# A change to a kernel

A Trainium2 kernel in raw Bass. Each change is traced through the code before it is run; then its result is given, and at the end why.

## The inputs

From the reference program:

~~~python
kernel_name = 'mk_adj_preln_d2_adj_r2_fe60d5'
~~~

The reference program's inputs, by name, type and shape:

~~~text
x: float32 [64, 128, 128]
adj: float32 [128, 128]
L0_gnn_W: float32 [128, 384]
L1_gnn_Wg0: float32 [128, 128]
L1_gnn_bg0: float32 [128]
L1_gnn_Wg1: float32 [128, 128]
L1_gnn_bg1: float32 [128]
L1_gnn_Wih: float32 [4, 512, 128]
L1_gnn_Whh: float32 [4, 512, 128]
L1_gnn_bih: float32 [4, 512]
L1_gnn_bhh: float32 [4, 512]
~~~

## The kernel

This version passes the check below. Parts that the changes do not touch are left out, as marked.

~~~python
from contextlib import ExitStack
import concourse.bass as bass
from concourse import mybir
F32 = mybir.dt.float32
F32R = mybir.dt.float32r
BF16 = mybir.dt.bfloat16
ALU = mybir.AluOpType
ACT = mybir.ActivationFunctionType
AX_X = mybir.AxisListType.X
ds = bass.ds
LN_EPS = 1e-5
MASKED = -1e30
BANK = 512
MAX_SKIP = 4
def gnn_block(
    nc: bass.Bass,
    x: bass.AP,
    adj: bass.AP,
    W_qkv: bass.AP,
    Wg0: bass.AP,
    bg0: bass.AP,
    Wg1: bass.AP,
# ... lines 23 to 28 left out
):
    B, N, D = x.shape
    P = 128
    assert N == P and D == P
    HEADS = 4
    HD = D // HEADS
    SCALE = float(HD) ** -0.5
    GB = BANK // N
    GROUPS = B // GB
    GT = GB * N
    GATES = 4
    SIDE = 4
    STAGES = []
    first = 0
    for p, cb in ((1, 4), (2, 8), (3, 8), (4, 16)):
        rounds = B // cb // SIDE
        STAGES.append((p, cb, rounds, first))
        first += rounds * SIDE * p
    ITEMS = first
    with ExitStack() as ctx:
        def sb(name, shape, dt=F32):
            return ctx.enter_context(nc.sbuf_tensor(name, shape, dt))
        def sem(name):
            return ctx.enter_context(nc.semaphore(name))
        X = sb("X", [P, B, D])
        H_hi = sb("H_hi", [P, B * N], F32R)
        H_lo = sb("H_lo", [P, B * N], F32R)
        W_hi = sb("W_hi", [P, 2, MAX_SKIP, GATES * P], F32R)
        W_lo = sb("W_lo", [P, 2, MAX_SKIP, GATES * P], F32R)
# ... lines 58 to 64 left out
        bg_rows = sb("bg_rows", [1, 2, D])
        bg_f = sb("bg_f", [1, 2, GB, D])
        bg_hi = sb("bg_hi", [1, 2, GB, D], F32R)
        bg_lo = sb("bg_lo", [1, 2, GB, D], F32R)
        ones_row = sb("ones_row", [1, P], F32R)
        ones_f = sb("ones_f", [1, P])
        bias_rows = sb("bias_rows", [2 * MAX_SKIP * GATES, P])
        bias_2 = sb("bias_2", [P, 2 * MAX_SKIP * GATES])
        bias = sb("bias", [P, MAX_SKIP * GATES])
# ... lines 74 to 80 left out
        released = sb("released", [P, 2])
        rmax = sb("rmax", [P, HEADS * GB])
        rec = sb("rec", [P, GB * HEADS])
        S_hi = sb("S_hi", [P, SIDE, BANK], F32R)
        S_lo = sb("S_lo", [P, SIDE, BANK], F32R)
        arena = sb("arena", [P, 21 * BANK + 2 * GB * HEADS])
        at = [0]
        def take(n):
            v = arena[:, at[0]:at[0] + n]
            at[0] += n
            return v
# ... lines 92 to 104 left out
        C = MAX_SKIP * GATES
        wst = [X[:, B - 2 * C:B - C, :], X[:, B - C:B, :]]
        EARLY = (B - 2 * C) // GB
        at[0] = 0
        sig_i = take(2 * BANK).rearrange("p (s n) -> p s n", s=2)
        tanh_g = take(2 * BANK).rearrange("p (s n) -> p s n", s=2)
        sig_f = take(2 * BANK).rearrange("p (s n) -> p s n", s=2)
        sig_o = take(SIDE * BANK).rearrange("p (s n) -> p s n", s=SIDE)
        cell = take(SIDE * BANK).rearrange("p (s n) -> p s n", s=SIDE)
        ig = take(2 * BANK).rearrange("p (s n) -> p s n", s=2)
        tanh_c = take(2 * BANK).rearrange("p (s n) -> p s n", s=2)
        h_f = take(2 * BANK).rearrange("p (s n) -> p s n", s=2)
        at[0] = 0
        h_out = take(2 * BANK).rearrange("p (s n) -> p s n", s=2)
        assert at[0] <= 21 * BANK
        ps = ctx.enter_context(nc.psum_tensor("ps", [P, 8, BANK], F32))
        psS = ps[:, 0:HEADS, :]
        psA = ps[:, 4, :]
        psB = ps[:, 5, :]
# ... lines 124 to 130 left out
        bg_copied = sem("bg_copied")
        bg_hi_ready = sem("bg_hi_ready")
        bg_ready = sem("bg_ready")
# ... lines 134 to 178 left out
        H_ready = sem("H_ready")
        gate_sums = sem("gate_sums")
        gate_acts = sem("gate_acts")
        ig_ready = sem("ig_ready")
        fc_ready = sem("fc_ready")
        cells = sem("cells")
        tanhs = sem("tanhs")
        h_f_ready = sem("h_f_ready")
        s_hi_ready = sem("s_hi_ready")
        steps = sem("steps")
        h_sum = sem("h_sum")
        hT_out = sem("hT_out")
        out_ready = sem("out_ready")
        out_stored = sem("out_stored")
        block = ctx.enter_context(nc.Block())
        def tokens(T, chunk, p, cb, t):
            v = T[:, ds(chunk * (cb * N), cb * N)].rearrange("k (b n) -> k b n", n=N)
            return v[:, :, 0:N // p * p].rearrange("k b (w q) -> k b w q", q=p)[:, :, :, t]
        def width(p, cb):
            return cb * (N // p)
        class Step:
            def __init__(self, k, at=None):
                at = k if at is None else at
                self.k, self.par, self.at = k, at % 2, at
                self.front, self.mid, self.back = at < GROUPS, 1 <= at <= GROUPS, 2 <= at
                self.next1, self.next2 = at + 1 < GROUPS, at + 2 < GROUPS
                self.prep = at == 1
        def pipeline(eng, iteration):
            iteration(Step(0))
            iteration(Step(1))
            iteration(Step(2))
            iteration(Step(3))
            with eng.Fori(0, (GROUPS - 6) // 2) as r:
                iteration(Step(r * 2 + 4, 4))
                iteration(Step(r * 2 + 5, 5))
            for k in range(GROUPS - 2, GROUPS + 2):
                iteration(Step(k))
        @block.sync
        def _(sp):
            def load(g):
                sp.dma_start(X[:, ds(g * GB, GB), :],
                             x[ds(g * GB, GB), :, :].rearrange("b n d -> n b d")).then_inc(x_loaded, 16)
            load(0)
            sp.dma_start(adj_sb[:], adj).then_inc(w_loaded, 16)
            sp.dma_start(bg_rows[:, 0, :], bg0.rearrange("(a n) -> a n", a=1)).then_inc(bg_loaded, 16)
            sp.dma_start(bg_rows[:, 1, :], bg1.rearrange("(a n) -> a n", a=1)).then_inc(bg_loaded, 16)
            sp.wait_ge(x_loaded, 16)
            load(1)
            sp.dma_start(wst[0], Wih.rearrange("p (c j) i -> j (p c) i", j=P)).then_inc(lstm_w_loaded, 16)
            sp.dma_start(wst[1], Whh.rearrange("p (c j) i -> j (p c) i", j=P)).then_inc(lstm_w_loaded, 16)
            with sp.Fori(2, EARLY) as g:
                sp.wait_ge(x_loaded, g * 16)
                load(g)
            sp.wait_ge(wT_done, 2 * MAX_SKIP)
            with sp.Fori(EARLY, GROUPS) as g:
                sp.wait_ge(x_loaded, g * 16)
                load(g)
            with sp.Fori(0, GROUPS) as g:
                sp.wait_ge(out_ready, g + 1)
                sp.dma_start(out[ds(g * GB, GB), :, :].rearrange("b n d -> n b d"),
                             X[:, ds(g * GB, GB), :]).then_inc(out_stored, 16)
            sp.wait_ge(out_stored, 16 * GROUPS)
        @block.gpsimd
        def _(pool):
            g_ = nc.gpsimd
            g_.memset(minus_half[:], -0.5)
            g_.memset(eps[:], LN_EPS)
            g_.memset(ident[:], 0.0)
            g_.memset(v_sb[:, :, :, :, HD:HD + 1], 1.0).then_inc(pool_chain, 1)
            pool.wait_ge(pool_chain, 1)
            g_.affine_select(out=ident[:], in_=ident[:], compare_op=ALU.not_equal, fill=1.0, base=0,
                             pattern=[[-1, P]], channel_multiplier=1).then_inc(pool_chain, 1)
            pool.wait_ge(pool_chain, 2)
            g_.tensor_copy(ident_bf[:], ident[:]).then_inc(consts, 1)
            def rsqrt(layer, g, var, ve, done):
                pool.wait_ge(var, g + 1)
                g_.tensor_tensor(veps[:, layer, :], mv[:, layer, :, 1], eps[:], ALU.add).then_inc(ve, 1)
                pool.wait_ge(ve, g + 1)
                g_.tensor_tensor(rstd[:, layer, :], veps[:, layer, :], minus_half[:], ALU.pow).then_inc(done, 1)
            rsqrt(0, 0, var1, veps1, rstd1)
            rsqrt(0, 1, var1, veps1, rstd1)
            def iteration(s):
                if s.next2:
                    rsqrt(0, s.k + 2, var1, veps1, rstd1)
                if s.mid:
                    rsqrt(1, s.k - 1, var2, veps2, rstd2)
            pipeline(pool, iteration)
            done = 0
            for p, cb, rounds, first in STAGES:
                n_cols = width(p, cb)
                if p == 1:
                    continue
                with pool.Fori(0, rounds) as r:
                    for t in range(1, p):
                        for c in range(SIDE):
                            n = r * (SIDE * p) + (first + t * SIDE + c)
                            pool.wait_ge(gate_acts, n * 4 + (8 + 2))
                            pool.wait_ge(cells, n + 1)
                            g_.tensor_tensor(ig[:, c % 2, 0:n_cols], sig_i[:, c % 2, 0:n_cols],
                                             tanh_g[:, c % 2, 0:n_cols], ALU.mult).then_inc(ig_ready, 1)
        @block.scalar
        def _(act):
# ... lines 281 to 286 left out
            def exp(s, half):
                act.wait_ge(shifted, s.k * 2 - 1 + half)
                part = prob[:, 2 * half * GT:2 * (half + 1) * GT]
                a_.activation(part, part, ACT.Exp, scale=SCALE).then_inc(exp_ready, 1)
            def read_probT(s, half):
                act.wait_ge(probT_done, s.k * 2 - 1 + half)
                a_.activation(probT[:, 2 * half:2 * half + 2, :], psS[:, 2 * half:2 * half + 2, :], ACT.Copy)\
                    .then_inc(probT_ready, 1)
# ... lines 295 to 340 left out
            act.wait_ge(x2_ready, GROUPS)
            a_.activation(sig_i[:, 0, 0:1], bias[:, 0:1], ACT.Sigmoid).then_inc(gate_acts, 8)
            for p, cb, rounds, first in STAGES:
                n_cols = width(p, cb)
                with act.Fori(0, rounds) as r:
                    def gates(t, c):
                        n = r * (SIDE * p) + (first + t * SIDE + c)
                        for j, (gate, func, to) in enumerate((
                                (0, ACT.Sigmoid, sig_i[:, c % 2, 0:n_cols]), (2, ACT.Tanh, tanh_g[:, c % 2, 0:n_cols]),
                                (1, ACT.Sigmoid, sig_f[:, c % 2, 0:n_cols]), (3, ACT.Sigmoid, sig_o[:, c, 0:n_cols]))):
                            if t == 0 and gate == 1:
                                continue
                            if j == 0:
                                act.wait_ge(cells, n + 1)
                            if j == 3:
                                act.wait_ge(h_f_ready, n + 1)
                            act.wait_ge(gate_sums, n * 4 + (j + 1))
                            a_.activation(to, ps[:, 4 * (c % 2) + j, 0:n_cols], func,
                                          bias=bias[:, GATES * (p - 1) + gate:GATES * (p - 1) + gate + 1])\
                                .then_inc(gate_acts, 2 if t == 0 and j == 1 else 1)
                    def tanh(t, c):
                        n = r * (SIDE * p) + (first + t * SIDE + c)
                        act.wait_ge(cells, n + (2 + 1))
                        act.wait_ge(h_f_ready, n + 3)
                        a_.activation(tanh_c[:, c % 2, 0:n_cols], cell[:, c, 0:n_cols], ACT.Tanh).then_inc(tanhs, 1)
                    order = [(t, c) for t in range(p) for c in range(SIDE)]
                    for m, item in enumerate(order):
                        gates(*item)
                        if m:
                            tanh(*order[m - 1])
                    tanh(*order[-1])
        @block.tensor
        def _(pe):
            mm = nc.tensor.matmul
            def transposed(to, src, n=GB):
                for b in range(n):
                    last = nc.tensor.transpose(to[:, b * P:(b + 1) * P], src[:, b, :], ident[:])
                return last
# ... lines 379 to 382 left out
            def graph_linear(layer, hT_in):
                bias_of = lambda part: part[:, layer, :, :].rearrange("a b d -> a (b d)")
                mm(psB, ones_row[:], bias_of(bg_hi), start=True, stop=False)
                mm(psB, ones_row[:], bias_of(bg_lo), start=False, stop=False)
                for b in range(GB):
                    l = mm(psB[:, b * D:(b + 1) * D], hT_in[:, b * N:(b + 1) * N], wg[:, layer, :],
                           start=False, stop=b == GB - 1)
                return l
            def graph_mix():
                for b in range(GB):
                    l = mm(psA[:, b * N:(b + 1) * N], y_sb[:, b, :], adjT[:], start=True, stop=True)
                return l
            def transpose_prob(s, half):
                pe.wait_ge(exp_ready, s.k * 2 - 1 + half)
                pv = prob.rearrange("p (h b n) -> p h b n", h=HEADS, b=GB)
                for h in (2 * half, 2 * half + 1):
                    l = transposed(psS[:, h, :], pv[:, h, :, :])
                l.then_inc(probT_done, 1)
            def attend(s, half):
                pe.wait_ge(probT_ready, s.k * 2 - 1 + half)
                for b in range(GB):
                    for h in (2 * half, 2 * half + 1):
                        o = (b % 2) * HEADS + h
                        l = mm(psO[:, b // 2, o * (HD + 1):(o + 1) * (HD + 1)], probT[:, h, b * N:(b + 1) * N],
                               v_sb[:, 1 - s.par, b, h, :], start=True, stop=True)
                return l
            def put_mask(heads):
                for h in heads:
                    mm(psS[:, h, :].rearrange("p (b n) -> p b n", n=N), ident_bf[:],
                       mask[:].unsqueeze(1).to_broadcast([P, GB, N]), start=True, stop=False)
# ... lines 413 to 487 left out
            for s, (p, cb, rounds, first) in enumerate(STAGES):
                n_cols = width(p, cb)
                if p == 1:
                    pe.wait_ge(H_ready, GROUPS)
                with pe.Fori(0, rounds) as r:
                    for t in range(p):
                        for c in range(SIDE):
                            n = r * (SIDE * p) + (first + t * SIDE + c)
                            chunk = r * SIDE + c
                            if t:
                                pe.wait_ge(steps, n - 3)
                            elif p > 1:
                                p0, cb0, rounds0, first0 = STAGES[s - 1]
                                ratio = cb // cb0
                                lastc = ratio * c + ratio - 1
                                whole, part = lastc // SIDE, lastc % SIDE
                                pe.wait_ge(steps, r * (ratio * SIDE * p0)
                                           + (first0 + whole * SIDE * p0 + (p0 - 1) * SIDE + part + 1))
                            x_hi, x_lo = tokens(H_hi, chunk, p, cb, t), tokens(H_lo, chunk, p, cb, t)
                            for j, gate in enumerate((0, 2, 1, 3)):
                                if t == 0 and gate == 1:
                                    continue
                                pe.wait_ge(gate_acts, n * 4 + (j + 1))
                                to = ps[:, 4 * (c % 2) + j, 0:n_cols]
                                to3 = to.rearrange("k (b w) -> k b w", b=cb)
                                wi = slice(gate * P, (gate + 1) * P)
                                terms = [(to3, W_hi[:, 0, p - 1, wi], x_hi), (to3, W_hi[:, 0, p - 1, wi], x_lo),
                                         (to3, W_lo[:, 0, p - 1, wi], x_hi)]
                                if t:
                                    s_hi, s_lo = S_hi[:, c, 0:n_cols], S_lo[:, c, 0:n_cols]
                                    terms += [(to, W_hi[:, 1, p - 1, wi], s_hi), (to, W_hi[:, 1, p - 1, wi], s_lo),
                                              (to, W_lo[:, 1, p - 1, wi], s_hi)]
                                for m, (o, w, v) in enumerate(terms):
                                    l = mm(o, w, v, start=m == 0, stop=m == len(terms) - 1)
                                l.then_inc(gate_sums, 2 if t == 0 and j == 1 else 1)
            with pe.Fori(0, GROUPS // 2) as r:
                for u in range(2):
                    pe.wait_ge(h_sum, r * 2 + (u + 1))
                    transposed(ps[:, u, :], h_out[:, u, :].rearrange("p (b n) -> p b n", b=GB)).then_inc(hT_out, 1)
        @block.vector
        def _(dve):
            v_ = nc.vector
            def moments(layer, g, stats_ready, var):
                for b in range(GB):
                    l = v_.bn_stats(stats[:, layer, b, :], X[:, ds(g * GB + b, 1), :].rearrange("p a d -> p (a d)"))
                l.then_inc(stats_ready, 1)
                dve.wait_ge(stats_ready, g + 1)
                v_.memset(pause[:], 0.0)
                for b in range(GB):
                    l = v_.bn_aggr(mv[:, layer, b, :], stats[:, layer, b, :])
                l.then_inc(var, 1)
            def normalize(layer, g, to, rstd_ready, ready):
                dve.wait_ge(rstd_ready, g + 1)
                for b in range(GB):
                    l = v_.tensor_scalar(to[:, b, :], X[:, ds(g * GB + b, 1), :].rearrange("p a d -> p (a d)"),
                                         mv[:, layer, b, 0:1], rstd[:, layer, b:b + 1], ALU.subtract, ALU.mult)
                l.then_inc(ready, 1)
# ... lines 545 to 551 left out
            v_.memset(ones_f[:], 1.0).then_inc(bg_copied, 1)
# ... lines 553 to 559 left out
            v_.tensor_copy(bg_f[:], bg_rows[:].unsqueeze(2).to_broadcast([1, 2, GB, D])).then_inc(bg_copied, 1)
            dve.wait_ge(bg_copied, 2)
            v_.tensor_copy(ones_row[:], ones_f[:])
            v_.tensor_copy(bg_hi[:], bg_f[:]).then_inc(bg_hi_ready, 1)
            dve.wait_ge(bg_hi_ready, 1)
            v_.tensor_tensor(bg_lo[:], bg_f[:], bg_hi[:].bitcast(F32), ALU.subtract).then_inc(bg_ready, 1)
# ... lines 566 to 568 left out
            def shift(s, half):
                part = slice(2 * half * GB, 2 * (half + 1) * GB)
                v_.tensor_reduce(rmax[:, part], s3[:, part, :], AX_X, ALU.max).then_inc(max_ready, 1)
                dve.wait_ge(max_ready, s.k * 2 - 1 + half)
                v_.tensor_tensor(prob.rearrange("p (c n) -> p c n", n=N)[:, part, :], s3[:, part, :],
                                 rmax[:, part].unsqueeze(2).to_broadcast([P, 2 * GB, N]), ALU.subtract)\
                    .then_inc(shifted, 1)
# ... lines 576 to 613 left out
            v_.memset(released[:, 1:2], 0.0).then_inc(h_f_ready, 4)
            later = 0
            for p, cb, rounds, first in STAGES:
                n_cols = width(p, cb)
                with dve.Fori(0, rounds) as r:
                    def cell_part(t, c):
                        n = r * (SIDE * p) + (first + t * SIDE + c)
                        dve.wait_ge(gate_acts, n * 4 + (8 + 2 if t == 0 else 8 + 3))
                        if t == 0:
                            v_.tensor_tensor(cell[:, c, 0:n_cols], sig_i[:, c % 2, 0:n_cols],
                                             tanh_g[:, c % 2, 0:n_cols], ALU.mult).then_inc(cells, 1)
                            return
                        m = r * (SIDE * (p - 1)) + (later + (t - 1) * SIDE + c + 1)
                        v_.tensor_tensor(cell[:, c, 0:n_cols], sig_f[:, c % 2, 0:n_cols],
                                         cell[:, c, 0:n_cols], ALU.mult).then_inc(fc_ready, 1)
                        dve.wait_ge(fc_ready, m)
                        dve.wait_ge(ig_ready, m)
                        v_.tensor_tensor(cell[:, c, 0:n_cols], cell[:, c, 0:n_cols],
                                         ig[:, c % 2, 0:n_cols], ALU.add).then_inc(cells, 1)
                    def state_part(t, c):
                        n = r * (SIDE * p) + (first + t * SIDE + c)
                        chunk = r * SIDE + c
                        dve.wait_ge(gate_acts, n * 4 + (8 + 4))
                        dve.wait_ge(tanhs, n + 1)
                        if t == p - 1:
                            hi, lo = tokens(H_hi, chunk, p, cb, t), tokens(H_lo, chunk, p, cb, t)
                        else:
                            hi, lo = S_hi[:, c, 0:n_cols], S_lo[:, c, 0:n_cols]
                        h = h_f[:, c % 2, 0:n_cols]
                        v_.tensor_tensor(h, sig_o[:, c, 0:n_cols], tanh_c[:, c % 2, 0:n_cols], ALU.mult)\
                            .then_inc(h_f_ready, 1)
                        if t == p - 1:
                            h = h.rearrange("k (b w) -> k b w", b=cb)
                        dve.wait_ge(h_f_ready, n + (4 + 1))
                        v_.tensor_copy(hi, h).then_inc(s_hi_ready, 1)
                        dve.wait_ge(s_hi_ready, n + 1)
                        v_.tensor_tensor(lo, h, hi.bitcast(F32), ALU.subtract).then_inc(steps, 1)
                    order = [(t, c) for t in range(p) for c in range(SIDE)]
                    for m, item in enumerate(order):
                        cell_part(*item)
                        if m:
                            state_part(*order[m - 1])
                    state_part(*order[-1])
                later += rounds * SIDE * (p - 1)
            dve.wait_ge(steps, ITEMS)
            def h_whole(g, u):
                v_.tensor_tensor(h_out[:, u, :], H_hi[:, ds(g * GT, GT)].bitcast(F32),
                                 H_lo[:, ds(g * GT, GT)].bitcast(F32), ALU.add).then_inc(h_sum, 1)
            with dve.Fori(0, GROUPS // 2) as r:
                for u in range(2):
                    h_whole(r * 2 + u, u)
                for u in range(2):
                    g = r * 2 + u
                    dve.wait_ge(hT_out, g + 1)
                    xg = X[:, ds(g * GB, GB), :]
                    v_.tensor_tensor(xg, xg, ps[:, u, :].rearrange("p (b d) -> p b d", b=GB), ALU.add)\
                        .then_inc(out_ready, 1)
_INS = ['x', 'adj', 'L0_gnn_W', 'L1_gnn_Wg0', 'L1_gnn_bg0', 'L1_gnn_Wg1', 'L1_gnn_bg1', 'L1_gnn_Wih', 'L1_gnn_Whh',
        'L1_gnn_bih', 'L1_gnn_bhh']
def kernel(**inputs):
    import numpy as _np
    import concourse.bacc as _bacc
    from concourse import mybir as _mybir
    from concourse.bass_utils import run_bass_kernel_spmd as _run
    nc = _bacc.Bacc("TRN2", target_bir_lowering=False, num_devices=1)
    arrays, args = {}, []
    for name in _INS:
        a = _np.ascontiguousarray(inputs[name])
        arrays[f"in_{name}_dram"] = a
        args.append(nc.dram_tensor(f"in_{name}_dram", a.shape, _mybir.dt.from_np(a.dtype), kind="ExternalInput").ap())
    shape = inputs['x'].shape
    args.append(nc.dram_tensor("out_0_dram", shape, _mybir.dt.float32, kind="ExternalOutput").ap())
    gnn_block(nc, *args)
    r = _run(nc, [arrays], core_ids=[0])
    return r.results[0]["out_0_dram"]
~~~

## The check

Each version is built for the chip and then run in the instruction-level simulator with its race detector on. The run must end, and the outputs must be finite and agree with the reference within bounds. A version can fail by a data race, a semaphore race, a deadlock, NaN or inf, wrong values, a read of memory that it has not written, or a refusal by the build. The simulator fills memory that was never written with NaN and refuses most reads of bytes that still belong to an earlier tile.

## Change 1, to the kernel above

~~~diff
--- before.py
+++ after.py
@@ -37,14 +37,87 @@
     GROUPS = B // GB
     GT = GB * N
     GATES = 4
-    SIDE = 4
-    STAGES = []
-    first = 0
-    for p, cb in ((1, 4), (2, 8), (3, 8), (4, 16)):
-        rounds = B // cb // SIDE
-        STAGES.append((p, cb, rounds, first))
-        first += rounds * SIDE * p
-    ITEMS = first
+    BATCHES = {1: 4, 2: 8, 3: 8, 4: 16}
+    CHUNKS = {p: B // cb for p, cb in BATCHES.items()}
+    LOOPED = {1: 7, 2: 3, 3: 2, 4: 0}
+    RING = {1: 2, 2: 2, 3: 8, 4: 4}
+    OUT = "out"
+    def width(p):
+        return BATCHES[p] * (N // p)
+    class Item:
+        def __init__(self, p, t, chunk, n, par, ring, later, steps, needs, ahead):
+            self.needs, self.ahead = needs, ahead
+            self.p, self.t, self.chunk, self.n = p, t, chunk, n
+            self.par, self.ring = par, ring
+            self.later, self.steps = later, steps
+        def moved(self, rounds, items):
+            later = sum(1 for i in items if i.t != 0)
+            return Item(self.p, self.t, self.chunk + rounds * 2, self.n + rounds * len(items), self.par, self.ring,
+                        self.later + rounds * later, self.steps + rounds * len(items),
+                        self.needs + rounds * self.ahead, self.ahead)
+    segments = []
+    number = 0
+    later_steps = steps_before = 0
+    done_at = {}
+    def made(p, t, chunk):
+        nonlocal number, later_steps, steps_before
+        if t == OUT:
+            needs = 0
+        elif t:
+            needs = done_at[p, t - 1, chunk]
+        elif p > 1:
+            ratio = BATCHES[p] // BATCHES[p - 1]
+            needs = done_at[p - 1, p - 2, ratio * chunk + ratio - 1]
+        else:
+            needs = 0
+        it = Item(p, t, chunk, number, number % 2, chunk % 2, later_steps, steps_before, needs, 0)
+        if t != OUT:
+            done_at[p, t, chunk] = steps_before + 1
+        number += 1
+        later_steps += t not in (0, OUT)
+        steps_before += t != OUT
+        return it
+    def straight(p, t, chunk):
+        segments.append((1, [made(p, t, chunk)]))
+    for p in range(1, MAX_SKIP + 1):
+        d, last_diagonal = 0, CHUNKS[p] + p - 2
+        while d <= last_diagonal:
+            if LOOPED[p] and d == CHUNKS[p] - 2 * LOOPED[p]:
+                here = [(t, d + e - t) for e in range(2) for t in range(p)]
+                assert len(here) % 2 == 0
+                rounds = [[made(p, t, c + 2 * r) for t, c in here] for r in range(LOOPED[p])]
+                for m, it in enumerate(rounds[0]):
+                    it.ahead = rounds[1][m].needs - it.needs
+                    assert all(it.needs + r * it.ahead >= rounds[r][m].needs for r in range(LOOPED[p]))
+                    assert all(it.needs + r * it.ahead < rounds[r][m].steps for r in range(LOOPED[p]))
+                segments.append((LOOPED[p], rounds[0]))
+                d += 2 * LOOPED[p]
+                continue
+            for t in range(p):
+                if 0 <= d - t < CHUNKS[p]:
+                    straight(p, t, d - t)
+            if p == MAX_SKIP and CHUNKS[p] <= d < last_diagonal:
+                straight(p, OUT, d - CHUNKS[p])
+            d += 1
+    for chunk in range(CHUNKS[MAX_SKIP] - 2, CHUNKS[MAX_SKIP]):
+        straight(MAX_SKIP, OUT, chunk)
+    def walk(eng, visit):
+        prev = None
+        for rounds, items in segments:
+            if rounds == 1:
+                for it in items:
+                    visit(it, prev)
+                    prev = it
+                continue
+            assert prev.p == items[-1].p and prev.t == items[-1].t and prev.n + 1 == items[0].n
+            with eng.Fori(0, rounds) as r:
+                back = items[-1].moved(-1, items).moved(r, items)
+                for it in items:
+                    it = it.moved(r, items)
+                    visit(it, back)
+                    back = it
+            prev = items[-1].moved(rounds - 1, items)
+        visit(None, prev)
     with ExitStack() as ctx:
         def sb(name, shape, dt=F32):
             return ctx.enter_context(nc.sbuf_tensor(name, shape, dt))
@@ -63,9 +136,8 @@
         wqkv = sb("wqkv", [P, 3 * D])
         wg = sb("wg", [P, 2, D])
         bg_rows = sb("bg_rows", [1, 2, D])
-        bg_f = sb("bg_f", [1, 2, GB, D])
-        bg_hi = sb("bg_hi", [1, 2, GB, D], F32R)
-        bg_lo = sb("bg_lo", [1, 2, GB, D], F32R)
+        bg_hi = sb("bg_hi", [1, 2, D], F32R)
+        bg_lo = sb("bg_lo", [1, 2, D], F32R)
         ones_row = sb("ones_row", [1, P], F32R)
         ones_f = sb("ones_f", [1, P])
         bias_rows = sb("bias_rows", [2 * MAX_SKIP * GATES, P])
@@ -81,9 +153,10 @@
         released = sb("released", [P, 2])
         rmax = sb("rmax", [P, HEADS * GB])
         rec = sb("rec", [P, GB * HEADS])
-        S_hi = sb("S_hi", [P, SIDE, BANK], F32R)
-        S_lo = sb("S_lo", [P, SIDE, BANK], F32R)
-        arena = sb("arena", [P, 21 * BANK + 2 * GB * HEADS])
+        STATE = max(RING[p] * width(p) for p in range(1, MAX_SKIP + 1))
+        S_hi = sb("S_hi", [P, STATE], F32R)
+        S_lo = sb("S_lo", [P, STATE], F32R)
+        arena = sb("arena", [P, 18 * BANK + STATE])
         at = [0]
         def take(n):
             v = arena[:, at[0]:at[0] + n]
@@ -106,17 +179,11 @@
         wst = [X[:, B - 2 * C:B - C, :], X[:, B - C:B, :]]
         EARLY = (B - 2 * C) // GB
         at[0] = 0
-        sig_i = take(2 * BANK).rearrange("p (s n) -> p s n", s=2)
-        tanh_g = take(2 * BANK).rearrange("p (s n) -> p s n", s=2)
-        sig_f = take(2 * BANK).rearrange("p (s n) -> p s n", s=2)
-        sig_o = take(SIDE * BANK).rearrange("p (s n) -> p s n", s=SIDE)
-        cell = take(SIDE * BANK).rearrange("p (s n) -> p s n", s=SIDE)
-        ig = take(2 * BANK).rearrange("p (s n) -> p s n", s=2)
-        tanh_c = take(2 * BANK).rearrange("p (s n) -> p s n", s=2)
-        h_f = take(2 * BANK).rearrange("p (s n) -> p s n", s=2)
-        at[0] = 0
-        h_out = take(2 * BANK).rearrange("p (s n) -> p s n", s=2)
-        assert at[0] <= 21 * BANK
+        pair = lambda: take(2 * BANK).rearrange("p (s n) -> p s n", s=2)
+        sig_i, tanh_g, sig_f, sig_o, ig, tanh_c, h_f = (pair() for _ in range(7))
+        cell = take(STATE)
+        h_out = take(4 * BANK).rearrange("p (s n) -> p s n", s=4)
+        assert at[0] <= 18 * BANK + STATE
         ps = ctx.enter_context(nc.psum_tensor("ps", [P, 8, BANK], F32))
         psS = ps[:, 0:HEADS, :]
         psA = ps[:, 4, :]
@@ -128,7 +195,7 @@
         w_loaded = sem("w_loaded")
         lstm_w_loaded = sem("lstm_w_loaded")
         bg_loaded = sem("bg_loaded")
-        bg_copied = sem("bg_copied")
+        ones_set = sem("ones_set")
         bg_hi_ready = sem("bg_hi_ready")
         bg_ready = sem("bg_ready")
         consts = sem("consts")
@@ -187,15 +254,21 @@
         s_hi_ready = sem("s_hi_ready")
         steps = sem("steps")
         h_sum = sem("h_sum")
-        hT_out = sem("hT_out")
+        x_added = sem("x_added")
         out_ready = sem("out_ready")
         out_stored = sem("out_stored")
         block = ctx.enter_context(nc.Block())
-        def tokens(T, chunk, p, cb, t):
-            v = T[:, ds(chunk * (cb * N), cb * N)].rearrange("k (b n) -> k b n", n=N)
-            return v[:, :, 0:N // p * p].rearrange("k b (w q) -> k b w q", q=p)[:, :, :, t]
-        def width(p, cb):
-            return cb * (N // p)
+        def tokens(T, it):
+            p, size = it.p, BATCHES[it.p] * N
+            v = T[:, ds(it.chunk * size, size)].rearrange("k (b n) -> k b n", n=N)
+            return v[:, :, 0:N // p * p].rearrange("k b (w q) -> k b w q", q=p)[:, :, :, it.t]
+        def slot(T, it):
+            w = width(it.p)
+            if RING[it.p] == CHUNKS[it.p]:
+                return T[:, ds(it.chunk * w, w)]
+            at = it.ring
+            return T[:, at * w:(at + 1) * w]
+        OUT_GROUPS = BATCHES[MAX_SKIP] // GB
         class Step:
             def __init__(self, k, at=None):
                 at = k if at is None else at
@@ -233,10 +306,15 @@
             with sp.Fori(EARLY, GROUPS) as g:
                 sp.wait_ge(x_loaded, g * 16)
                 load(g)
-            with sp.Fori(0, GROUPS) as g:
-                sp.wait_ge(out_ready, g + 1)
+            def store(g):
                 sp.dma_start(out[ds(g * GB, GB), :, :].rearrange("b n d -> n b d"),
                              X[:, ds(g * GB, GB), :]).then_inc(out_stored, 16)
+            with sp.Fori(0, GROUPS - OUT_GROUPS) as g:
+                sp.wait_ge(x_added, g + 1)
+                store(g)
+            with sp.Fori(0, OUT_GROUPS) as g:
+                sp.wait_ge(out_ready, g + 1)
+                store(g + (GROUPS - OUT_GROUPS))
             sp.wait_ge(out_stored, 16 * GROUPS)
         @block.gpsimd
         def _(pool):
@@ -263,19 +341,21 @@
                 if s.mid:
                     rsqrt(1, s.k - 1, var2, veps2, rstd2)
             pipeline(pool, iteration)
-            done = 0
-            for p, cb, rounds, first in STAGES:
-                n_cols = width(p, cb)
-                if p == 1:
-                    continue
-                with pool.Fori(0, rounds) as r:
-                    for t in range(1, p):
-                        for c in range(SIDE):
-                            n = r * (SIDE * p) + (first + t * SIDE + c)
-                            pool.wait_ge(gate_acts, n * 4 + (8 + 2))
-                            pool.wait_ge(cells, n + 1)
-                            g_.tensor_tensor(ig[:, c % 2, 0:n_cols], sig_i[:, c % 2, 0:n_cols],
-                                             tanh_g[:, c % 2, 0:n_cols], ALU.mult).then_inc(ig_ready, 1)
+            def visit(it, prev):
+                if it and it.t == OUT and it.chunk < CHUNKS[MAX_SKIP] - 1:
+                    for j in range(OUT_GROUPS):
+                        g = it.chunk * OUT_GROUPS + j
+                        pool.wait_ge(gate_acts, it.n * 4 + (8 + j + 1))
+                        xg = X[:, g * GB:(g + 1) * GB, :]
+                        g_.tensor_tensor(xg, xg, h_out[:, j, :].rearrange("p (b d) -> p b d", b=GB), ALU.add)\
+                            .then_inc(x_added, 1)
+                elif it and it.t != 0 and it.t != OUT:
+                    w = width(it.p)
+                    pool.wait_ge(gate_acts, it.n * 4 + (8 + 2))
+                    pool.wait_ge(cells, it.steps + 1)
+                    g_.tensor_tensor(ig[:, it.par, 0:w], sig_i[:, it.par, 0:w], tanh_g[:, it.par, 0:w], ALU.mult)\
+                        .then_inc(ig_ready, 1)
+            walk(pool, visit)
         @block.scalar
         def _(act):
             a_ = nc.scalar
@@ -340,35 +420,33 @@
             act.wait_ge(att_read, GROUPS)
             act.wait_ge(x2_ready, GROUPS)
             a_.activation(sig_i[:, 0, 0:1], bias[:, 0:1], ACT.Sigmoid).then_inc(gate_acts, 8)
-            for p, cb, rounds, first in STAGES:
-                n_cols = width(p, cb)
-                with act.Fori(0, rounds) as r:
-                    def gates(t, c):
-                        n = r * (SIDE * p) + (first + t * SIDE + c)
-                        for j, (gate, func, to) in enumerate((
-                                (0, ACT.Sigmoid, sig_i[:, c % 2, 0:n_cols]), (2, ACT.Tanh, tanh_g[:, c % 2, 0:n_cols]),
-                                (1, ACT.Sigmoid, sig_f[:, c % 2, 0:n_cols]), (3, ACT.Sigmoid, sig_o[:, c, 0:n_cols]))):
-                            if t == 0 and gate == 1:
-                                continue
-                            if j == 0:
-                                act.wait_ge(cells, n + 1)
-                            if j == 3:
-                                act.wait_ge(h_f_ready, n + 1)
-                            act.wait_ge(gate_sums, n * 4 + (j + 1))
-                            a_.activation(to, ps[:, 4 * (c % 2) + j, 0:n_cols], func,
-                                          bias=bias[:, GATES * (p - 1) + gate:GATES * (p - 1) + gate + 1])\
-                                .then_inc(gate_acts, 2 if t == 0 and j == 1 else 1)
-                    def tanh(t, c):
-                        n = r * (SIDE * p) + (first + t * SIDE + c)
-                        act.wait_ge(cells, n + (2 + 1))
-                        act.wait_ge(h_f_ready, n + 3)
-                        a_.activation(tanh_c[:, c % 2, 0:n_cols], cell[:, c, 0:n_cols], ACT.Tanh).then_inc(tanhs, 1)
-                    order = [(t, c) for t in range(p) for c in range(SIDE)]
-                    for m, item in enumerate(order):
-                        gates(*item)
-                        if m:
-                            tanh(*order[m - 1])
-                    tanh(*order[-1])
+            def gates(it):
+                w = width(it.p)
+                for j, (gate, func, to) in enumerate(((0, ACT.Sigmoid, sig_i), (2, ACT.Tanh, tanh_g),
+                                                      (1, ACT.Sigmoid, sig_f), (3, ACT.Sigmoid, sig_o))):
+                    if it.t == 0 and gate == 1:
+                        continue
+                    if j == 0:
+                        act.wait_ge(cells, it.steps + 1)
+                    if j == 3:
+                        act.wait_ge(h_f_ready, it.steps + 1)
+                    act.wait_ge(gate_sums, it.n * 4 + (j + 1))
+                    col = GATES * (it.p - 1) + gate
+                    a_.activation(to[:, it.par, 0:w], ps[:, 4 * it.par + j, 0:w], func, bias=bias[:, col:col + 1])\
+                        .then_inc(gate_acts, 2 if it.t == 0 and j == 1 else 1)
+            def visit(it, prev):
+                if it and it.t != OUT:
+                    gates(it)
+                if prev and prev.t != OUT:
+                    w = width(prev.p)
+                    act.wait_ge(cells, prev.steps + (2 + 1))
+                    act.wait_ge(h_f_ready, prev.steps + 1)
+                    a_.activation(tanh_c[:, prev.par, 0:w], slot(cell, prev), ACT.Tanh).then_inc(tanhs, 1)
+                if it and it.t == OUT and it.chunk < CHUNKS[MAX_SKIP] - 1:
+                    for j in range(OUT_GROUPS):
+                        act.wait_ge(gate_sums, it.n * 4 + (j + 1))
+                        a_.activation(h_out[:, j, :], ps[:, 4 * it.par + j, :], ACT.Copy).then_inc(gate_acts, 1)
+            walk(act, visit)
         @block.tensor
         def _(pe):
             mm = nc.tensor.matmul
@@ -381,9 +459,10 @@
             nc.tensor.transpose(ps[:, 0, 0:P], adj_sb[:], ident[:])
             nc.tensor.transpose(ps[:, 0, P:P + 2 * C], bias_rows[:], ident[0:2 * C, 0:2 * C]).then_inc(adjT_done, 1)
             def graph_linear(layer, hT_in):
-                bias_of = lambda part: part[:, layer, :, :].rearrange("a b d -> a (b d)")
-                mm(psB, ones_row[:], bias_of(bg_hi), start=True, stop=False)
-                mm(psB, ones_row[:], bias_of(bg_lo), start=False, stop=False)
+                psB3 = psB.rearrange("p (b d) -> p b d", d=D)
+                for part in (bg_hi, bg_lo):
+                    mm(psB3, ones_row[:], part[:, layer, :].unsqueeze(1).to_broadcast([1, GB, D]),
+                       start=part is bg_hi, stop=False)
                 for b in range(GB):
                     l = mm(psB[:, b * D:(b + 1) * D], hT_in[:, b * N:(b + 1) * N], wg[:, layer, :],
                            start=False, stop=b == GB - 1)
@@ -485,45 +564,39 @@
                                    kT[h * HD:(h + 1) * HD, b * N:(b + 1) * N], start=False, stop=b == GB - 1)
                     l.then_inc(scores_done, 1)
             pipeline(pe, iteration)
-            for s, (p, cb, rounds, first) in enumerate(STAGES):
-                n_cols = width(p, cb)
-                if p == 1:
-                    pe.wait_ge(H_ready, GROUPS)
-                with pe.Fori(0, rounds) as r:
-                    for t in range(p):
-                        for c in range(SIDE):
-                            n = r * (SIDE * p) + (first + t * SIDE + c)
-                            chunk = r * SIDE + c
-                            if t:
-                                pe.wait_ge(steps, n - 3)
-                            elif p > 1:
-                                p0, cb0, rounds0, first0 = STAGES[s - 1]
-                                ratio = cb // cb0
-                                lastc = ratio * c + ratio - 1
-                                whole, part = lastc // SIDE, lastc % SIDE
-                                pe.wait_ge(steps, r * (ratio * SIDE * p0)
-                                           + (first0 + whole * SIDE * p0 + (p0 - 1) * SIDE + part + 1))
-                            x_hi, x_lo = tokens(H_hi, chunk, p, cb, t), tokens(H_lo, chunk, p, cb, t)
-                            for j, gate in enumerate((0, 2, 1, 3)):
-                                if t == 0 and gate == 1:
-                                    continue
-                                pe.wait_ge(gate_acts, n * 4 + (j + 1))
-                                to = ps[:, 4 * (c % 2) + j, 0:n_cols]
-                                to3 = to.rearrange("k (b w) -> k b w", b=cb)
-                                wi = slice(gate * P, (gate + 1) * P)
-                                terms = [(to3, W_hi[:, 0, p - 1, wi], x_hi), (to3, W_hi[:, 0, p - 1, wi], x_lo),
-                                         (to3, W_lo[:, 0, p - 1, wi], x_hi)]
-                                if t:
-                                    s_hi, s_lo = S_hi[:, c, 0:n_cols], S_lo[:, c, 0:n_cols]
-                                    terms += [(to, W_hi[:, 1, p - 1, wi], s_hi), (to, W_hi[:, 1, p - 1, wi], s_lo),
-                                              (to, W_lo[:, 1, p - 1, wi], s_hi)]
-                                for m, (o, w, v) in enumerate(terms):
-                                    l = mm(o, w, v, start=m == 0, stop=m == len(terms) - 1)
-                                l.then_inc(gate_sums, 2 if t == 0 and j == 1 else 1)
-            with pe.Fori(0, GROUPS // 2) as r:
-                for u in range(2):
-                    pe.wait_ge(h_sum, r * 2 + (u + 1))
-                    transposed(ps[:, u, :], h_out[:, u, :].rearrange("p (b n) -> p b n", b=GB)).then_inc(hT_out, 1)
+            def visit(it, prev):
+                if it is None:
+                    return
+                if it.t == OUT:
+                    for j in range(OUT_GROUPS):
+                        pe.wait_ge(gate_acts, it.n * 4 + (j + 1))
+                        pe.wait_ge(h_sum, it.chunk * OUT_GROUPS + (j + 1))
+                        transposed(ps[:, 4 * it.par + j, :], h_out[:, j, :].rearrange("p (b n) -> p b n", b=GB))\
+                            .then_inc(gate_sums, 1)
+                    return
+                w = width(it.p)
+                if it.p == 1:
+                    pe.wait_ge(H_ready, it.chunk + 1)
+                else:
+                    pe.wait_ge(steps, it.needs)
+                x_hi, x_lo = tokens(H_hi, it), tokens(H_lo, it)
+                for j, gate in enumerate((0, 2, 1, 3)):
+                    if it.t == 0 and gate == 1:
+                        continue
+                    pe.wait_ge(gate_acts, it.n * 4 + (j + 1))
+                    to = ps[:, 4 * it.par + j, 0:w]
+                    to3 = to.rearrange("k (b w) -> k b w", b=BATCHES[it.p])
+                    wx = slice(gate * P, (gate + 1) * P)
+                    terms = [(to3, W_hi[:, 0, it.p - 1, wx], x_hi), (to3, W_hi[:, 0, it.p - 1, wx], x_lo),
+                             (to3, W_lo[:, 0, it.p - 1, wx], x_hi)]
+                    if it.t:
+                        s_hi, s_lo = slot(S_hi, it), slot(S_lo, it)
+                        terms += [(to, W_hi[:, 1, it.p - 1, wx], s_hi), (to, W_hi[:, 1, it.p - 1, wx], s_lo),
+                                  (to, W_lo[:, 1, it.p - 1, wx], s_hi)]
+                    for m, (o, wt, v) in enumerate(terms):
+                        l = mm(o, wt, v, start=m == 0, stop=m == len(terms) - 1)
+                    l.then_inc(gate_sums, 2 if it.t == 0 and j == 1 else 1)
+            walk(pe, visit)
         @block.vector
         def _(dve):
             v_ = nc.vector
@@ -549,7 +622,7 @@
             moments(0, 1, stats1, var1)
             dve.wait_ge(xnT_done, 1)
             normalize(0, 1, xn, rstd1, xn_ready)
-            v_.memset(ones_f[:], 1.0).then_inc(bg_copied, 1)
+            v_.memset(ones_f[:], 1.0).then_inc(ones_set, 1)
             dve.wait_ge(adjT_done, 1)
             v_.tensor_scalar(mask[:], adj_sb[:], 0.0, MASKED, ALU.is_equal, ALU.mult)
             v_.tensor_copy(adjT[:], ps[:, 0, 0:P])
@@ -557,12 +630,11 @@
             dve.wait_ge(prep_done, 1)
             v_.tensor_tensor(bias[:], bias_2[:, 0:C], bias_2[:, C:2 * C], ALU.add)
             dve.wait_ge(bg_loaded, 32)
-            v_.tensor_copy(bg_f[:], bg_rows[:].unsqueeze(2).to_broadcast([1, 2, GB, D])).then_inc(bg_copied, 1)
-            dve.wait_ge(bg_copied, 2)
+            dve.wait_ge(ones_set, 1)
             v_.tensor_copy(ones_row[:], ones_f[:])
-            v_.tensor_copy(bg_hi[:], bg_f[:]).then_inc(bg_hi_ready, 1)
+            v_.tensor_copy(bg_hi[:], bg_rows[:]).then_inc(bg_hi_ready, 1)
             dve.wait_ge(bg_hi_ready, 1)
-            v_.tensor_tensor(bg_lo[:], bg_f[:], bg_hi[:].bitcast(F32), ALU.subtract).then_inc(bg_ready, 1)
+            v_.tensor_tensor(bg_lo[:], bg_rows[:], bg_hi[:].bitcast(F32), ALU.subtract).then_inc(bg_ready, 1)
             s3 = psS.rearrange("p h (b n) -> p (h b) n", n=N)
             o4 = psO[:, :, 0:2 * HEADS * (HD + 1)].rearrange("p a (c d) -> p a c d", d=HD + 1)
             r3 = rec[:].rearrange("p (a c) -> p a c", a=2)
@@ -611,63 +683,57 @@
             pipeline(dve, iteration)
             dve.wait_ge(gate_acts, 8)
             v_.memset(released[:, 0:1], 0.0).then_inc(cells, 2)
-            v_.memset(released[:, 1:2], 0.0).then_inc(h_f_ready, 4)
-            later = 0
-            for p, cb, rounds, first in STAGES:
-                n_cols = width(p, cb)
-                with dve.Fori(0, rounds) as r:
-                    def cell_part(t, c):
-                        n = r * (SIDE * p) + (first + t * SIDE + c)
-                        dve.wait_ge(gate_acts, n * 4 + (8 + 2 if t == 0 else 8 + 3))
-                        if t == 0:
-                            v_.tensor_tensor(cell[:, c, 0:n_cols], sig_i[:, c % 2, 0:n_cols],
-                                             tanh_g[:, c % 2, 0:n_cols], ALU.mult).then_inc(cells, 1)
-                            return
-                        m = r * (SIDE * (p - 1)) + (later + (t - 1) * SIDE + c + 1)
-                        v_.tensor_tensor(cell[:, c, 0:n_cols], sig_f[:, c % 2, 0:n_cols],
-                                         cell[:, c, 0:n_cols], ALU.mult).then_inc(fc_ready, 1)
-                        dve.wait_ge(fc_ready, m)
-                        dve.wait_ge(ig_ready, m)
-                        v_.tensor_tensor(cell[:, c, 0:n_cols], cell[:, c, 0:n_cols],
-                                         ig[:, c % 2, 0:n_cols], ALU.add).then_inc(cells, 1)
-                    def state_part(t, c):
-                        n = r * (SIDE * p) + (first + t * SIDE + c)
-                        chunk = r * SIDE + c
-                        dve.wait_ge(gate_acts, n * 4 + (8 + 4))
-                        dve.wait_ge(tanhs, n + 1)
-                        if t == p - 1:
-                            hi, lo = tokens(H_hi, chunk, p, cb, t), tokens(H_lo, chunk, p, cb, t)
-                        else:
-                            hi, lo = S_hi[:, c, 0:n_cols], S_lo[:, c, 0:n_cols]
-                        h = h_f[:, c % 2, 0:n_cols]
-                        v_.tensor_tensor(h, sig_o[:, c, 0:n_cols], tanh_c[:, c % 2, 0:n_cols], ALU.mult)\
-                            .then_inc(h_f_ready, 1)
-                        if t == p - 1:
-                            h = h.rearrange("k (b w) -> k b w", b=cb)
-                        dve.wait_ge(h_f_ready, n + (4 + 1))
-                        v_.tensor_copy(hi, h).then_inc(s_hi_ready, 1)
-                        dve.wait_ge(s_hi_ready, n + 1)
-                        v_.tensor_tensor(lo, h, hi.bitcast(F32), ALU.subtract).then_inc(steps, 1)
-                    order = [(t, c) for t in range(p) for c in range(SIDE)]
-                    for m, item in enumerate(order):
-                        cell_part(*item)
-                        if m:
-                            state_part(*order[m - 1])
-                    state_part(*order[-1])
-                later += rounds * SIDE * (p - 1)
-            dve.wait_ge(steps, ITEMS)
-            def h_whole(g, u):
-                v_.tensor_tensor(h_out[:, u, :], H_hi[:, ds(g * GT, GT)].bitcast(F32),
-                                 H_lo[:, ds(g * GT, GT)].bitcast(F32), ALU.add).then_inc(h_sum, 1)
-            with dve.Fori(0, GROUPS // 2) as r:
-                for u in range(2):
-                    h_whole(r * 2 + u, u)
-                for u in range(2):
-                    g = r * 2 + u
-                    dve.wait_ge(hT_out, g + 1)
-                    xg = X[:, ds(g * GB, GB), :]
-                    v_.tensor_tensor(xg, xg, ps[:, u, :].rearrange("p (b d) -> p b d", b=GB), ALU.add)\
-                        .then_inc(out_ready, 1)
+            v_.memset(released[:, 1:2], 0.0).then_inc(h_f_ready, 2)
+            def cell_part(it):
+                w = width(it.p)
+                c = slot(cell, it)
+                dve.wait_ge(gate_acts, it.n * 4 + (8 + 2 if it.t == 0 else 8 + 3))
+                if it.t == 0:
+                    v_.tensor_tensor(c, sig_i[:, it.par, 0:w], tanh_g[:, it.par, 0:w], ALU.mult).then_inc(cells, 1)
+                    return
+                v_.tensor_tensor(c, sig_f[:, it.par, 0:w], c, ALU.mult).then_inc(fc_ready, 1)
+                dve.wait_ge(fc_ready, it.later + 1)
+                dve.wait_ge(ig_ready, it.later + 1)
+                v_.tensor_tensor(c, c, ig[:, it.par, 0:w], ALU.add).then_inc(cells, 1)
+            def state_part(it):
+                w = width(it.p)
+                h = h_f[:, it.par, 0:w]
+                dve.wait_ge(gate_acts, it.n * 4 + (8 + 4))
+                dve.wait_ge(tanhs, it.steps + 1)
+                v_.tensor_tensor(h, sig_o[:, it.par, 0:w], tanh_c[:, it.par, 0:w], ALU.mult).then_inc(h_f_ready, 1)
+                if it.t == it.p - 1:
+                    hi, lo = tokens(H_hi, it), tokens(H_lo, it)
+                    h = h.rearrange("k (b w) -> k b w", b=BATCHES[it.p])
+                else:
+                    hi, lo = slot(S_hi, it), slot(S_lo, it)
+                dve.wait_ge(h_f_ready, it.steps + (2 + 1))
+                v_.tensor_copy(hi, h).then_inc(s_hi_ready, 1)
+                dve.wait_ge(s_hi_ready, it.steps + 1)
+                v_.tensor_tensor(lo, h, hi.bitcast(F32), ALU.subtract).then_inc(steps, 1)
+            def whole(it):
+                dve.wait_ge(steps, it.steps + 1)
+                for j in range(OUT_GROUPS):
+                    g = it.chunk * OUT_GROUPS + j
+                    if it.chunk:
+                        dve.wait_ge(x_added, g - OUT_GROUPS + 1)
+                    at_ = slice(g * GT, (g + 1) * GT)
+                    v_.tensor_tensor(h_out[:, j, :], H_hi[:, at_].bitcast(F32), H_lo[:, at_].bitcast(F32), ALU.add)\
+                        .then_inc(h_sum, 1)
+            def visit(it, prev):
+                if it and it.t != OUT:
+                    cell_part(it)
+                if prev and prev.t != OUT:
+                    state_part(prev)
+                    if prev.p == MAX_SKIP and prev.t == prev.p - 1:
+                        whole(prev)
+                if it and it.t == OUT and it.chunk == CHUNKS[MAX_SKIP] - 1:
+                    for j in range(OUT_GROUPS):
+                        g = it.chunk * OUT_GROUPS + j
+                        dve.wait_ge(gate_sums, it.n * 4 + (j + 1))
+                        xg = X[:, g * GB:(g + 1) * GB, :]
+                        v_.tensor_tensor(xg, xg, ps[:, 4 * it.par + j, :].rearrange("p (b d) -> p b d", b=GB), ALU.add)\
+                            .then_inc(out_ready, 1)
+            walk(dve, visit)
 _INS = ['x', 'adj', 'L0_gnn_W', 'L1_gnn_Wg0', 'L1_gnn_bg0', 'L1_gnn_Wg1', 'L1_gnn_bg1', 'L1_gnn_Wih', 'L1_gnn_Whh',
         'L1_gnn_bih', 'L1_gnn_bhh']
 def kernel(**inputs):
~~~

### Trace

**Step 1. Hunks in order.**
- Schedule: `SIDE`/`STAGES` give way to `BATCHES`, `CHUNKS`, `LOOPED`, `RING`, `Item`, `made`, `segments` and `walk`, so items run in diagonals.
- `bg_f` is dropped, and `bg_hi`/`bg_lo` shrink to `[1, 2, D]`.
- `S_hi`, `S_lo` and `cell` become rings of `STATE` columns; `sig_o` goes from four slots to two; the arena is resized; `h_out` gets four slots of its own.
- Semaphores: `bg_copied` becomes `ones_set`, and `hT_out` becomes `x_added`.
- `tokens` and `slot` take an item.
- sync: the store loop is split over `x_added` and `out_ready`.
- gpsimd: `ig` by parity, plus the X additions of OUT items.
- scalar: gates, tanh, and Copy of PSUM to `h_out`.
- tensor: broadcast bias operand, a walk with `needs`, and transposes in OUT items.
- vector: bias preparation, `cell_part`, `state_part`, `whole`, and the last X addition.

**Step 2. Sizes.** `RING[3] == CHUNKS[3]` looks intended, which gives B = 64. `LOOPED[1] = 7` fits 16 chunks. Then CHUNKS = 16, 8, 8, 4; widths are 512, 512, 336, 512; and STATE = max(1024, 1024, 2688, 2048) = 2688. Arena takes are 7·1024 + 2688 + 2048 = 11904, and 18·512 + 2688 = 11904, so the assert holds. Per-partition bytes: arena +4480, S +5120, `bg_f` −4096, hi and lo −6144, net −640. Space is not a concern.

**Step 3. Item lists.**
- p=1: n = 0, 1 straight, then seven rounds of two (2..15).
- p=2: n16 (0,0); n17 (0,1), n18 (1,0); three rounds of [(0,2),(1,1),(0,3),(1,2)] at n19..30; n31 (1,7).
- p=3: n32; 33–34; 35–37; 38–40; two rounds of six (41..52); 53–54; 55.
- p=4: diagonals 0–3 are n56..65; then (1,3) 66, (2,2) 67, (3,1) 68, OUT0 69; (2,3) 70, (3,2) 71, OUT1 72; (3,3) 73; OUT2 74, OUT3 75.

Each loop has an even item count and moves chunks by two, so `par` and `ring` hold from round to round.

**Step 4. Do the `needs` asserts build?** At p=2, (0,2) needs 2·2+2 = 6, then 10, then 14. Item (1,1) needs 18, then 22, then 26, below its own steps 20, 24, 28. At p=3, (0,4) needs 27 and (0,6) needs 31; (1,3) needs 39 and (1,5) needs 45, so ahead is 6. All are exact. In `walk`, prev n=1 meets first n=2, and n=18 meets 19. The builder-side asserts pass.

**Step 5. Bias path.** `bg_hi` is read by two matmuls through `unsqueeze(1).to_broadcast([1, GB, D])`, a 4×128 moving operand with zero step, 512 columns and one bank. `ones_set` reaches 1 before `ones_row` is copied. `bg_lo` reads `bg_rows` after the load wait of 32 and after `bg_hi_ready`. `bg_ready` follows these copies on the same engine, as before. No fault shows here.

**Step 6. Gate slots at p=1.** Items 0 and 1 use par 0 and 1, and cell slots 0 and 1. For n=2, ACT j=0 waits `cells` ≥ 3. That is 2 from `released` plus one from cell_part(0), so `sig_i[0]` has been consumed. cell_part(2) writes cell slot 0, whose last reader is tanh(0). DVE ran state_part(0) in visit(1,0), and that waited `tanhs` ≥ 1. So the p=1 ring of two is ordered.

**Step 7. The same question at p=2.** Two lines fix the cell slot: `at = it.ring` and `chunk % 2`. Columns are:
- n16 (0,0): 0:512
- n17 (0,1): 512:1024
- n18 (1,0): 0:512
- n19 (0,2): 0:512
- n20 (1,1): 512:1024
- n21 (0,3): 512:1024

Items 18 and 19 are neighbours in one slot, so who protects cell of 18 until its tanh has read it?

DVE visit(19, 18) runs `cell_part(it)` first, then `state_part(prev)`. For t == 0, cell_part(19) waits only `gate_acts` ≥ 19·4 + 10 = 86, then writes `slot(cell, it)` = 0:512. Gate activations of 19 start from 84: j=0 gives 85 and j=1 (increment 2) gives 87. The wait is met after the tanh_g activation.

ACT visit(19, 18) runs `gates(it)` in full, including j=3, and only then `a_.activation(tanh_c[...], slot(cell, prev), ACT.Tanh)`, reading 0:512. Its wait is `cells` ≥ 18+3 = 21, which cell_part(18) alone meets (2 + 19 = 21).

**Step 8. Could another wait order the two?** The earlier DVE wait on `tanhs` is in state_part(17), `it.steps + 1` = 18, covering tanh of items 0..17. The wait for 19, covering tanh(18), sits in state_part(18), after the write. ACT's `h_f_ready` ≥ 19 is about `tanh_c`. The gpsimd engine takes no part for t == 0. PE for n=19 waits `needs` 6 and bank release. The Trainium skill's architecture page says engines run in parallel and meet only through semaphores. Nothing makes cell_part(19) follow tanh(18).

The ACT queue places tanh(18) behind the remaining sig_o gate of 19, while DVE may write as soon as j=1 is done. The write and the read are unordered, and the write usually lands first, so tanh(18) would also take cell(19). This repeats at 20/21 and in every loop trip: (1,2) slot 0 is followed by (0,4) slot 0.

**Step 9. p=3 and p=4 rings.** Every chunk has its own slot: 8·336 = 2688 and 4·512 = 2048. An item's neighbour is another chunk. The hazard of step 7 stays at p=2.

**Step 10. OUT items between same-parity items.** `par` follows n but waits follow `steps`. Item 68 (steps 68) and item 70 (steps 69) share par 0. gates(70) j=3 writes `sig_o[:, 0]` after `h_f_ready` ≥ 70, while the h multiply of 68 brings it to 71. Is that read otherwise awaited? tanh(68) proves cell_part(68) done, hence `sig_i` is safe, but not state_part(68). The OUT0 transposes wait on `h_sum` 1..4 from chunk 0, an earlier item. The write of `sig_o` (and of `tanh_c` by tanh(70), waiting for 70) can meet state_part(68)'s read. A second unordered pair, later than the first.

**Step 11. OUT data path.** ACT copies to `h_out` after `gate_sums`; gpsimd reads SBUF only, as its lack of PSUM access requires. `whole` waits `x_added` ≥ g−3 before rewriting `h_out[j]`. The last chunk uses DVE from PSUM and `out_ready`. The stores wait 12 and 4 times. No cycle appears.

**Step 12. Weighing.** Build asserts, space and the p=1 stage look sound. The first fault met is at p=2: DVE cell_part(19) writing cell 0:512 against ACT tanh(18) reading it, with no semaphore between. It is present on every schedule, and wrong values would follow from it. The race detector should name it first. The OUT parity pair is a later fault of the same kind. The forecast is a data race.

Verdict before the run: it fails with a data race (chance of passing: 4 in 100).

### Result

The version failed with a data race.

~~~text
RaceCondition: Single-core race (core 0)
WRITE(arena) without proper synchronization with prior op READ(arena) which is Activation instruction #302, but this WRITE is only synchronized with Activation instructions through #300.
Prior Instruction I-850 : ACT Activation wait:S[h_f_ready]>=R[Activation_tmp_829] out=[dt.float32@arena_set+5120:[[11904, 128], [1, 512]]] in=[dt.float32@arena_set+7168:[[11904, 128], [1, 512]], 0, 1, 0] func=ActivationFunctionType.Tanh  update:S[tanhs]++1
Current Instruction I-4627 : DVE TensorTensor wait:S[gate_acts]>=R[DVE_tmp_4624] out=[dt.float32@arena_set+7168:[[11904, 128], [1, 512]]] in=[dt.float32@arena_set+512:[[11904, 128], [1, 512]], dt.float32@arena_set+1536:[[11904, 128], [1, 512]]] op=AluOpType.mult  update:S[cells]++1
~~~

## Trying a fix

Step 7 found it: Activation #302 is `tanh(18)` reading cell at 7168; I-4627 is `cell_part(19)`, whose `gate_acts` wait reaches only #300, `tanh_g` of 19. It needs a `tanhs` wait. Step 10's `sig_o`/`tanh_c` pairs, 68/70 and likewise 71/73, need one more `h_f_ready`.

~~~diff
--- before.py
+++ after.py
@@ -421,5 +421,5 @@
             act.wait_ge(x2_ready, GROUPS)
             a_.activation(sig_i[:, 0, 0:1], bias[:, 0:1], ACT.Sigmoid).then_inc(gate_acts, 8)
-            def gates(it):
+            def gates(it, prev):
                 w = width(it.p)
                 for j, (gate, func, to) in enumerate(((0, ACT.Sigmoid, sig_i), (2, ACT.Tanh, tanh_g),
@@ -430,5 +430,5 @@
                         act.wait_ge(cells, it.steps + 1)
                     if j == 3:
-                        act.wait_ge(h_f_ready, it.steps + 1)
+                        act.wait_ge(h_f_ready, it.steps + (2 if prev and prev.t == OUT else 1))
                     act.wait_ge(gate_sums, it.n * 4 + (j + 1))
                     col = GATES * (it.p - 1) + gate
@@ -437,5 +437,5 @@
             def visit(it, prev):
                 if it and it.t != OUT:
-                    gates(it)
+                    gates(it, prev)
                 if prev and prev.t != OUT:
                     w = width(prev.p)
@@ -690,4 +690,6 @@
                 dve.wait_ge(gate_acts, it.n * 4 + (8 + 2 if it.t == 0 else 8 + 3))
                 if it.t == 0:
+                    if it.p == 2:
+                        dve.wait_ge(tanhs, it.steps)
                     v_.tensor_tensor(c, sig_i[:, it.par, 0:w], tanh_g[:, it.par, 0:w], ALU.mult).then_inc(cells, 1)
                     return
~~~

`cell_part(19)` now waits `tanhs` ≥ 19, which counts `tanh(18)`. ACT reaches that tanh without `cell_part(19)`: `gates(19)` needs `h_f_ready` 20, given by `state_part(17)`. After an OUT item the larger wait counts `state_part(68)` or `state_part(71)`, which DVE runs before the next `cell_part`, so no cycle forms. `tanh_c` follows in ACT's queue. No space is added. The remaining risk is another fault hidden behind the first, perhaps in left-out lines. Chance of passing: 85 in 100.

The patched version passed the check.

The check confirms the patched version; it was not run on a chip. The `tanhs` wait cures the fault by putting `cell_part(19)` after `tanh(18)`; items 16 and 17 wait too, though neither shares a slot with the item before it. "`sig_o`/`tanh_c` pairs" is half false: the `tanh_c` writes were already ordered by `cells` ≥ 72 and ≥ 74. The `h_f_ready` hunk was not run alone, so its need is shown by the code.

## Why change 1 failed

Engines meet only at semaphores, by the Trainium skill's architecture page. Before the change, `cell` had four slots by `c`: neighbours never shared one, and `state_part` had waited `tanhs` for a slot's last reader before its next write.

The `sig_o` rule: that buffer follows `n` while its wait follows `steps`, and each OUT item shifts them apart.

A chip is exposed too: if DVE gets there first, `tanh(18)` takes another chunk's cell (not run).

The trace in hindsight. The forecast was right. Steps 7 and 8 decided it, naming the very pair.

One part of step 10 is false: "(and of `tanh_c` by tanh(70), waiting for 70)". tanh(70) also waits `cells` ≥ 72, which cell_part(70) meets, and DVE issues that after state_part(68). gates(71) moreover waits `h_f_ready` ≥ 71. That write is ordered.

The `sig_o` half stands by the printed waits, though no run showed it. The patched version makes the gate wait for one more count of `h_f_ready` after an OUT item.

"usually lands first" in step 8 is a guess, and so is "wrong values would follow from it" in step 12: the values are wrong only if the write comes before the read has finished. Step 5's "`bg_hi` is read by two matmuls" is loose: in one call of `graph_linear` one of the two bias matmuls reads `bg_hi` and the other reads `bg_lo`. B = 64 in step 2 was inferred; the printed row of 11904 confirms the arena size but not B, since `STATE` does not depend on B.

To carry over. When a schedule is reordered over ring buffers, list for each slot its items in order, and the wait that puts each write after the last read; a buffer that follows one count and a wait that follows another need this check too. If the engine that writes the slot handles the new item before it waits for the previous one's reader, two neighbours must not share a slot unless another wait covers that read.
